# A change to a kernel

A Trainium2 kernel in raw Bass. Each change is traced through the code before it is run; then its result is given, and at the end why.

## The inputs

From the reference program:

~~~python
kernel_name = 'mk_gnn_resnorm_d2_gnn_r8_9d0e0e'
~~~

The reference program's inputs, by name, type and shape:

~~~text
x: float32 [12500, 128]
src: int32 [200000]
dst: int32 [200000]
edge_weight: float32 [200000]
L0_gnn_W_ft: float32 [128, 128]
L0_gnn_b_ft: float32 [128]
L0_gnn_W_conv: float32 [128, 128]
L0_gnn_b_conv: float32 [128]
L0_gnn_velocity_factor: float32 []
L0_gnn_velocity_params: float32 [4]
L0_gnn_attention: float32 [4, 128]
L0_gnn_bn_scale: float32 [4, 128]
L0_gnn_bn_bias: float32 [4, 128]
L0_gnn_W1: float32 [512, 256]
L0_gnn_b1: float32 [256]
L0_gnn_ln_scale: float32 [256]
L0_gnn_ln_bias: float32 [256]
L0_gnn_W2: float32 [256, 128]
L0_gnn_b2: float32 [128]
L1_gnn_W: float32 [128, 128]
L1_gnn_b: float32 [128]
~~~

## The kernel

This version passes the check below. Parts that the changes do not touch are left out, as marked.

~~~python
import concourse.bass as bass
from concourse import mybir
from contextlib import ExitStack
P = 128
F = 128
VIEWS = 4
ROW = 132
TPU = 5
WIN = 56
SPAN = 112
LEAD = 6
CHUNK = 250
# ... lines 13 to 20 left out
def after(eng, sem, value):
    if isinstance(value, int) and value <= 0:
        return
    eng.wait_ge(sem, value)
# ... lines 25 to 53 left out
def resnorm_gnn(nc, x, src, dst, edge_weight, W_ft, b_ft, W_conv, b_conv, velocity_factor,
# ... lines 55 to 86 left out
    with top:
# ... lines 88 to 104 left out
        earlier = tensor(top, "earlier", [P, P])
# ... lines 106 to 179 left out
        LATE = 3
# ... lines 181 to 457 left out
        with nc.If(is_sorted()):
            with ExitStack() as ctx:
                zeros = tensor(ctx, "w_zeros", [P, max(AT_PART, F + 1)])
                at_src = [tensor(ctx, f"w_at_src{b}", [P, TPU], I32) for b in range(LATE)]
                src_row = [tensor(ctx, f"w_src_row{b}", [P, TPU, ROW]) for b in range(LATE)]
# ... lines 463 to 495 left out
                picked = sem(ctx, "w_picked")
                grid_picked = sem(ctx, "w_grid_picked")
                masked_ready = sem(ctx, "w_masked_ready")
                rows_in = [sem(ctx, f"w_rows_in{b}") for b in range(LATE)]
                rows_out = [sem(ctx, f"w_rows_out{b}") for b in range(LATE)]
                measured = sem(ctx, "w_measured")
                late_measured = sem(ctx, "w_late_measured")
                vector_step = sem(ctx, "w_vector_step")
                late_step = sem(ctx, "w_late_step")
                block = ctx.enter_context(nc.Block())
                BOTH = 2
                SPREADS = 5
                def early(spans):
                    return range(min(2 * spans, LATE))
                @block.sync
                def _(sp):
                    def load(i, spans):
                        for b in range(2 * spans):
                            u = 4 * i + b
                            if b == 0:
                                after(sp, win_split, i)
                            base = sp.value_load(unit_base[0:1, bass.ds(u, 1)], min_val=0,
                                                 max_val=N - WIN)
                            sp.dma_start(pos_win[:, b, :], node_table[bass.ds(base, WIN), F:ROW])\
                                .then_inc(window_in[b], 16)
                        for b in early(spans):
                            sp.wait_ge(rows_in[b], 16 * TPU * (i + 1))
                            sp.dma_start(gathered[bass.ds(4 * i + b, 1), :, :].rearrange("a p m -> (a p) m"),
                                         src_row[b][:, :, :].rearrange("p k f -> p (k f)"))\
                                .then_inc(rows_out[b], 16)
                    rounds(sp, SR, load, SLAST, BOTH)
                    for b in range(LATE):
                        sp.wait_ge(rows_out[b], 16 * (SR - (b not in early(SLAST))))
                    sp.wait_ge(tables_zeroed, 16 * (1 + SPLITS) * NG)
                @block.gpsimd
                def _(pool):
                    nc.gpsimd.iota(tile_start_i[:, :, :], [[P, NT], [0, 3]], base=0,
                                   channel_multiplier=0).then_inc(starts_counted, 1)
                    def gather(i, spans):
                        for b in early(spans):
                            gate(pool, index_ready, LATE * i + b + 1, pool_passed)
                            gate(pool, rows_out[b], 16 * i, pool_passed)
                            gate(pool, measured, LATE * (i - 1) + b + 1, pool_passed)
                            for k in range(TPU):
                                pool.indirect_dma_start(
                                    src_row[b][:, k, :], None, node_table,
                                    bass.IndirectOffsetOnAxis(ap=at_src[b][:, k:k + 1], axis=0),
                                ).then_inc(rows_in[b], 16)
                    rounds(pool, SR, gather, SLAST, BOTH)
                @block.scalar
                def _(act):
                    def stage(i, spans):
                        for b in range(2 * spans):
                            here = bass.ds((4 * i + b) * TPU, TPU)
                            after(act, spread, SPREADS * (i - 1) + b + 1)
                            nc.scalar.copy(slots[b][:, :], slot_b[:, here]).then_inc(slots_ready, 1)
                            if b < LATE:
                                after(act, rows_in[b], 16 * TPU * i)
                                nc.scalar.copy(at_src[b][:, :], src_i[:, here]).then_inc(index_ready, 1)
                            else:
                                after(act, spread, SPREADS * i)
                                after(act, masked_ready, TPU * i)
                                nc.scalar.copy(late_lo[:, :], src_lo[:, here])
                                nc.scalar.copy(late_hi[:, :], src_hi[:, here]).then_inc(late_staged, 1)
                        for h in range(spans):
                            g = 2 * i + h
                            act.dma_start(aggT_flat[bass.ds(g * (P * AT_PART), P * AT_PART)]
                                          .rearrange("(p m) -> p m", p=P), zeros[:, 0:AT_PART])\
                                .then_inc(tables_zeroed, 16)
                            for k in range(SPLITS):
                                act.dma_start(sums[k][bass.ds(g * SUM_PART, SUM_PART), :],
                                              zeros[0:SUM_PART, 0:F + 1]).then_inc(tables_zeroed, 16)
                    act.wait_ge(zeros_ready, 1)
                    rounds(act, SR, stage, SLAST, BOTH)
                @block.tensor
                def _(pe):
                    def round_of_units(i, spans):
                        def spread_slots(b):
                            pe.wait_ge(slots_ready, 4 * i + b + 1)
                            after(pe, pick_ready, SPREADS * i + b - 1 + (b == 0))
                            for k in range(TPU):
                                last = nc.tensor.matmul(pr[b % 2][0:WIN, k * P:(k + 1) * P],
                                                        slots[b][:, k:k + 1].to_broadcast([P, WIN]),
                                                        ident_b[:, :], start=True, stop=True)
                            last.then_inc(spread, 1)
                        def pick_positions(b):
                            pe.wait_ge(pick_ready, SPREADS * i + b + 1)
                            pe.wait_ge(win_split, i + 1)
                            if b < LATE:
                                after(pe, measured, LATE * (i - 1) + b + 1)
                            else:
                                after(pe, late_measured, i)
                            for k in range(TPU):
                                last = nc.tensor.matmul(pd[b % 2][:, b // 2, k, :],
                                                        pick[b][:, k * P:(k + 1) * P],
                                                        win_parts[:, b, :, :].rearrange("p j c -> p (j c)"),
                                                        start=True, stop=True)
                            last.then_inc(picked, 1)
                        spread_slots(0)
                        for b in range(1, 2 * spans):
                            spread_slots(b)
                            pick_positions(b - 1)
                        if spans == BOTH:
                            pe.wait_ge(late_staged, i + 1)
                            pe.wait_ge(pick_ready, SPREADS * i + 3)
                            for k in range(TPU):
                                last = nc.tensor.matmul(pr[0][:, k * P:(k + 1) * P],
                                                        late_lo[:, k:k + 1].to_broadcast([P, P]),
                                                        ident_b[:, :], start=True, stop=True)
                            last.then_inc(spread, 1)
                        pick_positions(2 * spans - 1)
                        if spans == BOTH:
                            for k in range(TPU):
                                if k == 0:
                                    pe.wait_ge(pick_ready, SPREADS * (i + 1))
                                    after(pe, masked_ready, TPU * i)
                                elif k >= 2:
                                    pe.wait_ge(masked_ready, TPU * i + k - 1)
                                for j in range(3):
                                    last = nc.tensor.matmul(
                                        pg[k % 2][:, :, :].rearrange("p t c -> p (t c)"),
                                        pick_lo[:, k * P:(k + 1) * P],
                                        grid_parts[:, j, :, :].rearrange("p t c -> p (t c)"),
                                        start=(j == 0), stop=(j == 2))
                                last.then_inc(grid_picked, 1)
                    pe.wait_ge(grid_split, 1)
                    rounds(pe, SR, round_of_units, SLAST, BOTH)
                @block.vector
                def _(dve):
                    nc.vector.memset(zeros[:, :], 0.0).then_inc(zeros_ready, 1)
                    dve.wait_ge(starts_counted, 1)
                    nc.vector.tensor_copy(tile_start[:, :, :], tile_start_i[:, :, :])\
                        .then_inc(starts_ready, 1)
                    dve.wait_ge(starts_ready, 1)
                    def split(chain, high, middle, low, rest, whole):
                        chain.link(nc.vector.tensor_copy(high, whole))
                        chain.link(nc.vector.tensor_tensor(rest, whole, high, ALU.subtract))
                        chain.link(nc.vector.tensor_copy(middle, rest))
                        return nc.vector.tensor_tensor(low, rest, middle, ALU.subtract)
                    split(Chain(dve, split_step), *(grid_parts[:, j, :, :] for j in range(3)),
                          grid_rest[:, :, :], pos_grid[:, :, :]).then_inc(grid_split, 1)
                    def measure(chain, u, b, src_pos):
                        chain.link(nc.vector.tensor_reduce(
                            dst_pos[b][:, :, :],
                            pd[b % 2][:, b // 2, :, :].rearrange("p k (j c) -> p k c j", j=3),
                            axis=AX.X, op=ALU.add))
                        chain.link(nc.vector.tensor_tensor(dpos[b][:, :, :], src_pos,
                                                           dst_pos[b][:, :, :], ALU.subtract))
                        chain.link(nc.vector.tensor_tensor(square[b][:, :, :], dpos[b][:, :, :],
                                                           dpos[b][:, :, :], ALU.mult))
                        nc.vector.tensor_reduce(dist[:, bass.ds(u * TPU, TPU)], square[b][:, :, :],
                                                axis=AX.X, op=ALU.add)
                        return nc.vector.tensor_reduce(dirs[:, bass.ds(u * TPU, TPU)], dpos[b][:, :, :],
                                                       axis=AX.X, op=ALU.add)
                    def measure_early(i, b):
                        dve.wait_ge(picked, 4 * i + b + 1)
                        dve.wait_ge(rows_in[b], 16 * TPU * (i + 1))
                        measure(Chain(dve, vector_step, 3 * (LATE * i + b)), 4 * i + b, b,
                                src_row[b][:, :, F:F + 3]).then_inc(measured, 1)
                    def round_of_units(i, spans):
                        n = 2 * spans
                        for b in range(n):
                            dve.wait_ge(window_in[b], 16 * (i + 1))
                        after(dve, picked, 4 * i)
                        split(Chain(dve, split_step, 3 * (i + 1)),
                              *(win_parts[:, 0:n, j, :] for j in range(3)),
                              win_rest[:, 0:n, :], pos_win[:, 0:n, 0:3]).then_inc(win_split, 1)
                        for b in range(2 * spans):
                            dve.wait_ge(spread, SPREADS * i + b + 1)
                            after(dve, picked, 4 * (i - 1) + b + 1)
# ... lines 666 to 678 stand in the diff
                                nc.vector.scalar_tensor_tensor(
                                    out=masked[:, k, :, :].rearrange("p t c -> p (t c)"),
                                    in0=tile_start[:, :, :].rearrange("p t c -> p (t c)"),
# ... lines 682 to 688 stand in the diff
                            chain.link(nc.vector.tensor_reduce(
                                late_pos[:, :, :], masked[:, :, :, :].rearrange("p k t c -> p k c t"),
                                axis=AX.X, op=ALU.add))
# ... lines 692 to 698 stand in the diff
                zeros = tensor(ctx, "zeros", [P, ZEROS])
                at_src = [tensor(ctx, f"at_src{a}", [P, TPU], I32) for a in range(2)]
                at_dst = [tensor(ctx, f"at_dst{a}", [P, TPU], I32) for a in range(2)]
                src_row = [tensor(ctx, f"src_row{a}", [P, TPU, ROW]) for a in range(2)]
                dst_pos = [tensor(ctx, f"dst_pos{a}", [P, TPU, 4]) for a in range(2)]
                dpos = tensor(ctx, "dpos", [P, TPU, 3])
                square = tensor(ctx, "square", [P, TPU, 3])
                zeros_ready = sem(ctx, "zeros_ready")
                pos_split = sem(ctx, "pos_split")
                tables_zeroed = sem(ctx, "tables_zeroed")
                index_ready = sem(ctx, "index_ready")
                rows_in = [sem(ctx, f"rows_in{a}") for a in range(2)]
                rows_out = [sem(ctx, f"rows_out{a}") for a in range(2)]
                measured = sem(ctx, "measured")
                vector_step = sem(ctx, "vector_step")
                block = ctx.enter_context(nc.Block())
                @block.sync
                def _(sp):
                    sp.dma_start(pos_table, node_table[:, F:ROW]).then_inc(pos_split, 16)
                    sp.wait_ge(zeros_ready, 1)
                    n = 0
                    for to, of in clears([by_partition(t[0:SUM_ROWS, :]) for t in (agg, *sums)], zeros):
                        sp.dma_start(to, of).then_inc(tables_zeroed, 16)
                        n += 1
                    def store(g):
                        for a in range(2):
                            sp.wait_ge(rows_in[a], 16 * 2 * TPU * (g + 1))
                            sp.dma_start(gathered[2 * g + a, :, :].squeeze() if isinstance(g, int) else
                                         gathered[bass.ds(2 * g + a, 1), :, :].rearrange("a p m -> (a p) m"),
                                         src_row[a][:, :, :].rearrange("p k f -> p (k f)"))\
                                .then_inc(rows_out[a], 16)
                    rounds(sp, NG, store)
                    for a in range(2):
                        sp.wait_ge(rows_out[a], 16 * NG)
                    sp.wait_ge(tables_zeroed, 16 * n)
                @block.gpsimd
                def _(pool):
                    pool.wait_ge(pos_split, 16)
                    def gather(g):
                        for a in range(2):
                            u = 2 * g + a
                            gate(pool, index_ready, 2 * (u + 1), pool_passed)
                            gate(pool, rows_out[a], 16 * g, pool_passed)
                            gate(pool, measured, u - 1, pool_passed)
                            for k in range(TPU):
                                pool.indirect_dma_start(
                                    src_row[a][:, k, :], None, node_table,
                                    bass.IndirectOffsetOnAxis(ap=at_src[a][:, k:k + 1], axis=0),
                                ).then_inc(rows_in[a], 16)
                                pool.indirect_dma_start(
                                    dst_pos[a][:, k, :], None, pos_table,
                                    bass.IndirectOffsetOnAxis(ap=at_dst[a][:, k:k + 1], axis=0),
                                ).then_inc(rows_in[a], 16)
                    rounds(pool, NG, gather)
                @block.scalar
                def _(act):
                    def indices(g):
                        for a in range(2):
                            u = 2 * g + a
                            after(act, rows_in[a], 16 * 2 * TPU * g)
                            nc.scalar.copy(at_src[a][:, :], src_i[:, bass.ds(u * TPU, TPU)])\
                                .then_inc(index_ready, 1)
                            nc.scalar.copy(at_dst[a][:, :], dst_i[:, bass.ds(u * TPU, TPU)])\
                                .then_inc(index_ready, 1)
                    rounds(act, NG, indices)
                @block.vector
                def _(dve):
                    nc.vector.memset(zeros[:, :], 0.0).then_inc(zeros_ready, 1)
                    def measure(g):
                        for a in range(2):
                            u = 2 * g + a
                            chain = Chain(dve, vector_step, 3 * u)
                            dve.wait_ge(rows_in[a], 16 * 2 * TPU * (g + 1))
                            chain.link(nc.vector.tensor_tensor(dpos[:, :, :], src_row[a][:, :, F:F + 3],
                                                               dst_pos[a][:, :, 0:3], ALU.subtract))
                            chain.link(nc.vector.tensor_tensor(square[:, :, :], dpos[:, :, :],
                                                               dpos[:, :, :], ALU.mult))
                            nc.vector.tensor_reduce(dist[:, bass.ds(u * TPU, TPU)], square[:, :, :],
                                                    axis=AX.X, op=ALU.add)
                            chain.link(nc.vector.tensor_reduce(dirs[:, bass.ds(u * TPU, TPU)],
                                                               dpos[:, :, :], axis=AX.X, op=ALU.add))
                            dve.nop().then_inc(measured, 1)
# ... lines 781 to 846 left out
        with nc.If(is_sorted()):
            with ExitStack() as ctx:
                row_in = [tensor(ctx, f"w_row_in{b}", [P, TPU, ROW]) for b in range(LATE)]
# ... lines 850 to 857 left out
                rows_in = [sem(ctx, f"w_rows_in_b{b}") for b in range(LATE)]
# ... lines 859 to 869 left out
                def units(i, spans):
                    for s in range(spans):
# ... lines 872 to 874 left out
                def _(sp):
                    def load(i, spans):
                        for g, s, u, b in units(i, spans):
                            if b % 4 == LATE:
# ... lines 879 to 885 left out
                def _(dve):
                    nc.vector.memset(nothing[:, :], 0.0).then_inc(nothing_ready, 1)
                    def weigh(i, spans):
                        for g, s, u, b in units(i, spans):
# ... lines 890 to 905 left out
                def _(act):
# ... lines 907 to 910 left out
                    def weigh(i, spans):
                        for g, s, u, b in units(i, spans):
                            j = b // 4
                            if b % 4 == 0 and j < spans // 2:
                                after(act, late_in[j], 16 * TPU * i)
                                nc.scalar.copy(at_late[j][:, :],
                                               src_i[:, bass.ds((u + LATE) * TPU, TPU)])\
# ... lines 918 to 930 left out
                def _(pe):
                    pe.wait_ge(nothing_ready, 1)
                    def sum_units(i, spans):
                        for g, s, u, b in units(i, spans):
                            h, late = s % 2, b % 4 == LATE
# ... lines 936 to 957 left out
                def _(pool):
# ... lines 959 to 973 left out
                    def serve(i, spans):
                        for s in range(spans):
                            g, j = ALL * i + s, s // 2
                            u = 2 * ALL * i + 4 * j + LATE
                            late = s % 2 == 0 and j < spans // 2
# ... lines 979 to 2041 left out
~~~

## The check

Each version is built for the chip and then run in the instruction-level simulator with its race detector on. The run must end, and the outputs must be finite and agree with the reference within bounds. A version can fail by a data race, a semaphore race, a deadlock, NaN or inf, wrong values, a read of memory that it has not written, or a refusal by the build. The simulator fills memory that was never written with NaN and refuses most reads of bytes that still belong to an earlier tile. The race detector takes semaphore waits and drains, with what follows from them, as order. Queue order serves between TensorE's matmuls and transposes, except in the row-tile case below; on another engine it does not order a compute instruction's write after an earlier compute instruction's read, whatever the distance. It also counts as data races, when nothing orders them, two engines on one PSUM bank and 32-partition quadrant, reads included; two matmuls from different row tiles of one tiling mode into one bank and quadrant; and two Pool instructions in which different Q7 cores both read or both write the same 16 partitions, the cores being counted from each operand's start partition. A wait on an engine's compute instruction covers its earlier compute instructions. Most reads of SBUF or PSUM bytes last written under another tensor's name are refused, padding included.

## Change 1, to the kernel above

~~~diff
--- before.py
+++ after.py
@@ -666,13 +666,18 @@
                             nc.vector.tensor_scalar(pick[b][:, :], pr[b % 2][0:WIN, 0:TPU * P],
                                                     count_p[0:WIN, 0:1], None, ALU.is_equal)\
                                 .then_inc(pick_ready, 1)
+                            if b >= 2:
+                                measure_early(i, b - 2)
                         if spans == BOTH:
                             dve.wait_ge(spread, SPREADS * (i + 1))
                             after(dve, grid_picked, TPU * i)
                             nc.vector.tensor_scalar(pick_lo[:, :], pr[0][:, 0:TPU * P],
                                                     count_p[:, 0:1], None, ALU.is_equal)\
                                 .then_inc(pick_ready, 1)
-                        measure_early(i, 0)
+                        if spans == BOTH:
+                            measure_early(i, LATE - 1)
+                        else:
+                            measure_early(i, 0)
                         if spans == BOTH:
                             for k in range(TPU):
                                 dve.wait_ge(grid_picked, TPU * i + k + 1)
@@ -682,7 +687,8 @@
                                     scalar=late_hi[:, k:k + 1],
                                     in1=pg[k % 2][:, :, :].rearrange("p t c -> p (t c)"),
                                     op0=ALU.is_equal, op1=ALU.mult).then_inc(masked_ready, 1)
-                        measure_early(i, 1)
+                        if spans < BOTH:
+                            measure_early(i, 1)
                         if spans == BOTH:
                             dve.wait_ge(masked_ready, TPU * (i + 1))
                             chain = Chain(dve, late_step, 4 * i)
@@ -692,7 +698,6 @@
                             dve.wait_ge(picked, 4 * (i + 1))
                             measure(chain, 4 * i + LATE, LATE, late_pos[:, :, :])\
                                 .then_inc(late_measured, 1)
-                            measure_early(i, 2)
                     rounds(dve, SR, round_of_units, SLAST, BOTH)
         with nc.Else():
             with ExitStack() as ctx:
~~~

### Trace

1. The hunks.
- Hunk 1: `measure_early(i, b - 2)` is added inside the pick loop for b ≥ 2. It waits on `picked` and `rows_in`, reads `pd`, `src_row`, uses `vector_step`, and increments `measured`.
- Hunk 2: after `pick_lo`, a full round calls `measure_early(i, LATE - 1)`; a short round keeps `measure_early(i, 0)`.
- Hunk 3: `measure_early(i, 1)` after the masked loop stays only for short rounds.
- Hunk 4: the trailing `measure_early(i, 2)` is removed.

2. VectorE order in a full round.
Old: split, pick0..pick3, pick_lo, m0, masked, m1, late, m2.
New: split, pick0, pick1, pick2, m0, pick3, m1, pick_lo, m2, masked, late.
m0, m1, m2 keep their order, so `vector_step` bases 3(3i+b) and `measured` values 3i+1..3i+3 are unchanged. Short rounds run b = 0, 1 only and equal the old code.

3. Does any wait close a cycle?
TensorE order: spread0, spread1, P0, spread2, P1, spread3, P2, late spread, P3, grid matmuls (P = `pick_positions`).
m0 needs `picked` ≥ 4i+1; P0 needs `pick_ready` ≥ 5i+1, given by pick0. m1 needs P1, which needs pick1. m2 needs P2, which needs pick2. The `after(pe, measured, LATE * (i - 1) + b + 1)` waits refer to the previous round.
`rows_in[b]` ≥ 80(i+1) needs `index_ready`. ScalarE stage b=2 waits `spread` ≥ 5(i-1)+3 and `rows_in[2]` ≥ 80i, both from the earlier round. The Pool gates on `rows_out` and `measured` are also earlier-round. `late_staged` needs `masked_ready` ≥ 5i, delivered in round i-1. No cycle forms.

4. Who else touches the bank of each `pd` tile?
TensorE writes `pd[b % 2][:, b // 2, k, :]`: P0 and P2 write `pd[0]`, P1 and P3 write `pd[1]`, all on 128 partitions. `measure` reads `pd[b % 2][:, b // 2, :, :]`. The allocation of `pd` is left out. `win_parts[:, b, :, :]` has 3×3 columns, so each half holds 5×9 fp32 = 180 bytes and a `pd` tile is 360 bytes, far below a 2 KiB bank. The parity index indicates both halves share one bank. The Trainium skill, PSUM — Partial Sum Buffer, states that two engines on one bank and quadrant collide even at disjoint columns.

5. m0 against P2, round 0.
m0's first reduce reads `pd[0][:, 0]` after `dve.wait_ge(picked, 4 * i + b + 1)`, value 1: P0 only.
P2 waits `pe.wait_ge(pick_ready, SPREADS * i + b + 1)`, value 3, `win_split` ≥ 1, and `after(pe, measured, ...)` with 3(-1)+3 = 0, which is skipped. It follows spread3, which waits `slots_ready` ≥ 4 and `pick_ready` ≥ 2.
`pick_ready` reaches 3 at pick2, the VectorE instruction just ahead of m0. So nothing P2 waits on comes after m0's read.
The other direction: before m0, VectorE has waited `spread` ≥ 3 (spread2, issued before P1 and P2), `picked` ≥ 1 and `rows_in[0]` ≥ 80. The gather follows `index_ready` ≥ 1, a ScalarE copy with no tie to P2.
How did the old order close this? m0 followed `dve.wait_ge(spread, SPREADS * (i + 1))`, value 5. The late spread is issued after P2, and a wait on TensorE covers its earlier instructions. m0 now runs ahead of that wait. P2's write to `pd[0]` and m0's read of `pd[0]` are unordered.

6. m1 against P3, round 0.
m1 reads `pd[1][:, 0]` after `picked` ≥ 2 and `spread` ≥ 4. P3 waits `pick_ready` ≥ 4, given by pick3 just ahead of m1, and `late_measured` ≥ 0, skipped. The late spread waits `pick_ready` ≥ 3 and `late_staged` ≥ 1, neither after m1. The old m1 followed `dve.wait_ge(grid_picked, ...)`, and the grid matmuls follow P3. The same conflict arises on `pd[1]`.

7. A middle round, i = 3. P2 waits `pick_ready` ≥ 18 and `measured` ≥ 9, the last from round 2's m2. m0 waits `picked` ≥ 13. Both conflicts recur in each full round.

8. Remaining places.
m2 waits `picked` ≥ 4i+3, which covers P2. The next `pd[0]` write is P0 of round i+1, behind `pick_ready` from a later VectorE instruction, so it is ordered.
The late measure reads `pd[1]` after `picked` ≥ 4(i+1); P1 of the next round waits for pick1, which is issued later.
`dst_pos`, `dpos` and `square` are per b, and `src_row[b]` reuse is gated by `measured`, which has the same values.
The branch depends on `is_sorted()`, whose definition is left out; the input order is not given.

9. Forecast. No deadlock and no changed arithmetic were found. The first fault is step 5: m0 reading `pd[0]` with no order against P2 writing the same tile, in round 0. The detector should flag it on any schedule. A pass would need the halves of `pd` in separate banks or the unsorted branch taken. A PSUM bank conflict, counted as a data race, is expected.

Verdict before the run: it fails with a data race (chance of passing: 9 in 100).

### Result

The version failed with a data race.

~~~text
PsumBankConflict: PSUM bank conflict (core 0): DVE READ(w_pd0) and the earlier PE WRITE(w_pd0) both use PSUM bank 6, partitions 0-31, and nothing orders them: the earlier instruction is PE instruction #257 and engine DVE is only synchronized with PE instructions through #242.
Prior Instruction I-1375 :  PE Matmult out=[dt.float32@w_pd0_set+81:[[90, 128], [1, 9]]] in=[dt.bfloat16@w_win_parts_set+18:[[36, 56], [1, 9]], dt.bfloat16@w_pick2_set+512:[[640, 56], [1, 128]]] start_tensor_calc=True stop_tensor_calc=True tile_size=(64, 128) tile_position=(0, 0)  update:S[w_picked]++1
Current Instruction I-1599 : DVE TensorReduce wait:S[w_rows_in0]>=80 out=[dt.float32@w_dst_pos0_set:[[15, 128], [1, 15]]] in=[dt.float32@w_pd0_set:[[90, 128], [9, 5], [1, 3], [3, 3]]] op=AluOpType.add axis=AxisListType.X  update:S[w_vector_step]++1
~~~

## Trying a fix

Step 5 found this: DVE instruction I-1599 is m0's reduce of `w_pd0`, I-1375 (PE #257) is a P2 matmul from `w_pick2`, and DVE is synchronized only through #242. P2 must wait for m0 of its own round, and, by step 6, P3 for m1. Waiting in `pick_positions` keeps the early measures.

~~~diff
--- before.py
+++ after.py
@@ -582,4 +582,6 @@
                             pe.wait_ge(pick_ready, SPREADS * i + b + 1)
                             pe.wait_ge(win_split, i + 1)
+                            if b >= 2:
+                                pe.wait_ge(measured, LATE * i + b - 1)
                             if b < LATE:
                                 after(pe, measured, LATE * (i - 1) + b + 1)
~~~

P2 now waits for `measured` 3i+1 and P3 for 3i+2, so each bank's reader finishes before its second writer. The risk is a deadlock, but m0 needs only P0 and its gather, while m1 needs spread3 and P1, all issued ahead of the new waits. Short rounds never reach b = 2. Later PSUM reads keep their waits. The left-out allocation could still hide another shared bank, though a pass is likely. Chance of passing: 90 in 100.

The patched version passed the check.

The run confirms that ordering P2 after m0 and P3 after m1 cures the fault; the P3 half was not tested alone, and nothing ran on a chip. It gives up those two overlaps. "P2 must wait": m0 waiting for `picked` ≥ 4i+3 would order them too, but later. "m0 needs only P0 and its gather": it also stands behind pick2, which waits for `spread` ≥ 3, still ahead of P2.

## Why change 1 failed

The rule, from the message and from the Trainium skill, PSUM — Partial Sum Buffer: two engines on one bank and quadrant need an order, even at disjoint columns. Before the change, `dve.wait_ge(spread, SPREADS * (i + 1))` covered P2, and `dve.wait_ge(grid_picked, TPU * i + k + 1)` covered P3.

By that skill page, a chip on which the two overlap raises `PSUM_COLLISION` and the reader mostly gets wrong data.

The trace in hindsight. Step 5 decided it: it named the pair in the message, the round, and the lost cover of `spread` ≥ 5.

Step 4 rested on the left-out allocation of `pd`. The message settles it: `w_pd0` has rows of 90 fp32, 360 bytes, and both halves conflict in one bank. Step 8's doubt over `is_sorted()` is settled too, since the `w_` tiles belong to that branch. The "skipped" waits of steps 5 and 6 rest on the left-out `rounds`; a value of 0 orders nothing either way.

No run reported the `pd[1]` conflict of step 6; the patched version orders it with `measured` ≥ 3i+2.

To carry over. When a PSUM read moves earlier on its engine, list the waits it now precedes, then check every access by another engine to the same bank and quadrant, other columns of the tile included, for an order in one direction or the other.
